# A change to a kernel

A Trainium2 kernel in Tile for eight cores. Each change is traced through the code before it is run; then its result is given, and at the end why.

## The inputs

From the reference program:

~~~python
kernel_name = 'mk_conv_preact_d1_conv_nchw64_r2_faa51e'
_drawn_inputs = setup_float32
def setup_float32(seed: int=0):
    np.random.seed(seed)
    _w = jnp.asarray
    def _rec_inputs():
        import jax
        import jax.numpy as jnp
        _gk = jax.random.key(0)
        x = 7.22e-05 + 1 * jax.random.normal(jax.random.fold_in(_gk, 1), (32, 32, 32, 32), jnp.float32)
        return x
    x = _rec_inputs()
    def _L0_conv_setup():
        import jax, jax.numpy as jnp
        import numpy as np
        PS = 8
        E = 8
        def patchify(x, ps):
            B, C, h, w = x.shape
            nv, nh = (h // ps, w // ps)
            xp = jnp.pad(x, ((0, 0), (0, 0), (1, 1), (1, 1)))
            k = ps + 2
            iv = jnp.arange(nv)[:, None] * ps + jnp.arange(k)[None, :]
            ih = jnp.arange(nh)[:, None] * ps + jnp.arange(k)[None, :]
            win = xp[:, :, iv[:, None, :, None], ih[None, :, None, :]]
            return win.reshape(B * nv * nh, C, k, k)
        def unpatchify(y, h, w, ps):
            y = y[:, :, 1:-1, 1:-1]
            nv, nh = (h // ps, w // ps)
            C = y.shape[1]
            p = y.reshape(-1, C, nv * nh, ps * ps)
            B = p.shape[0]
            p = p.transpose(0, 1, 3, 2)
            p = p.reshape(B, C, ps, ps, nv, nh)
            p = p.transpose(0, 1, 4, 2, 5, 3)
            return p.reshape(B, C, h, w)
        key = jax.random.key(0)
        k1, k2, k3 = jax.random.split(key, 3)
        C = 32
        x = jax.random.normal(k1, (32, C, 32, 32), dtype=jnp.float32)
        Wg = jax.random.normal(k2, (C, E), dtype=jnp.float32) * 0.05
        bg = jnp.zeros((E,), dtype=jnp.float32)
        Wexp = jax.random.normal(k3, (E, C, C, 3, 3), dtype=jnp.float32) * 0.05
        bexp = jnp.zeros((E, C), dtype=jnp.float32)
        return {'x': x, 'Wg': Wg, 'bg': bg, 'Wexp': Wexp, 'bexp': bexp}
    _L0_conv_all = _L0_conv_setup()
    _L0_conv_in = {k: v for k, v in _L0_conv_all.items() if k in ('Wg', 'bg', 'Wexp', 'bexp')}
    del _L0_conv_all
    return {'x': x, 'L0_conv_Wg': _L0_conv_in['Wg'], 'L0_conv_bg': _L0_conv_in['bg'], 'L0_conv_Wexp': _L0_conv_in['Wexp'], 'L0_conv_bexp': _L0_conv_in['bexp']}
def setup_float32(seed=0):
    import zlib
    import numpy as np
    out = dict(_drawn_inputs(seed))
    spreads = {'L0_conv_bg': (0.0, 0.1), 'L0_conv_bexp': (0.0, 0.8)}
    factors = {}
    for name, (base, spread) in spreads.items():
        noise = np.random.default_rng([zlib.crc32(name.encode()), seed]).standard_normal(out[name].shape)
        drawn = base * np.exp(spread * noise) if base else spread * noise
        out[name] = jnp.asarray(drawn.astype(out[name].dtype))
    for name, factor in factors.items():
        out[name] = (out[name] * factor).astype(out[name].dtype)
    return out
def setup_inputs():
    return {k: jnp.asarray(v).astype(jnp.bfloat16) for k, v in setup_float32(0).items()}
~~~

## The kernel

This version passes the check below.

~~~python
import numpy as np
import ml_dtypes
import concourse.tile as tile
import concourse.bass as bass
from concourse import mybir
from concourse.libnrt import (
    PhysicalAddress,
    get_dma_mask_from_physical,
    logical_to_physical_core_id,
)
BF = mybir.dt.bfloat16
F32 = mybir.dt.float32
A = mybir.AluOpType
AF = mybir.ActivationFunctionType
AX = mybir.AxisListType
def input_shard_spec():
    return {"x": (("core_a", "core_b", "hbm"), None, None, None)}
def _consts():
    eye = np.eye(128, dtype=np.float32)
    c8 = np.zeros((128, 8), np.float32)
    ind = np.zeros((128, 8, 5, 5), np.float32)
    seln = np.zeros((128, 2, 100), np.float32)
    dmask = np.zeros((128, 2, 25), np.float32)
    cnt = np.zeros((128, 5, 5), np.float32)
    for p in range(128):
        c8[p, p % 8] = 1.0
        for k in range(8):
            h, w = (128 * k + p) // 32, (128 * k + p) % 32
            for nv in range(5):
                for nh in range(5):
                    if 8 * nv - 1 <= h <= 8 * nv + 8 and 8 * nh - 1 <= w <= 8 * nh + 8:
                        ind[p, k, nv, nh] = 1.0
        b, c0 = p // 32, p % 32
        for n0 in range(25):
            m = 25 * c0 + n0
            dn = m // 32 - (25 * c0) // 32
            dmask[p, dn, n0] = 0.01
            seln[p, dn, 4 * (m // 32) + b] = 1.0
    cnt[:] = ind.sum(axis=(0, 1))[None]
    tie = np.tile(np.arange(8, 0, -1, dtype=np.float32), (128, 1))
    perm = np.zeros((128, 128), np.float32)
    for k in range(2):
        for b in range(4):
            for c in range(16):
                perm[32 * b + 16 * k + c, 64 * k + 16 * b + c] = 1.0
    cb = np.concatenate([eye, c8, ind.reshape(128, 200), perm], axis=1)
    cf = np.concatenate(
        [seln.reshape(128, 200), cnt.reshape(128, 25), dmask.reshape(128, 50), tie], axis=1
    )
    return cb.astype(ml_dtypes.bfloat16), cf.astype(np.float32)
def kernel(tc, ins, outs):
    nc = tc.nc
    x, wexp, bexp = ins["x"], ins["L0_conv_Wexp"], ins["L0_conv_bexp"]
    wg, bg = ins["L0_conv_Wg"], ins["L0_conv_bg"]
    out = outs[0]
    cb_np, cf_np = _consts()
    cbd = nc.inline_tensor(cb_np, name="cbd")
    cfd = nc.inline_tensor(cf_np, name="cfd")
    V, S, G, T = nc.vector, nc.scalar, nc.gpsimd, nc.tensor
    D = nc.dram_tensor("win_scratch", [800, 400], BF)
    D2 = nc.dram_tensor("wg_scratch", [3200, 8], BF)
    E = mybir.EngineType
    with (
        tc.sbuf_pool(name="sb", bufs=1) as sb,
        tc.psum_pool(name="pc", bufs=8) as pc,
        tc.manual_schedule(engines={E.PE, E.Activation, E.DVE, E.Pool, E.SP}),
    ):
        def bank():
            return pc.tile([128, 512], F32, name="ps")
        xt = sb.tile([128, 1024], BF, name="xt")
        cb = sb.tile([128, 464], BF, name="cb")
        cf = sb.tile([128, 283], F32, name="cf")
        wt = sb.tile([128, 576], BF, name="wt")
        wgs = sb.tile([128, 25, 8], BF, name="wgs")
        bgr = sb.tile([100, 8], BF, name="bgr")
        bm = sb.tile([64, 32], BF, name="bm")
        xw = sb.tile([128, 5, 5, 10, 10], BF, name="xw")
        wv = wexp.rearrange("e co ci kh kw -> (e co ci kh kw)").rearrange(
            "(ec r f) -> r ec f", r=2, f=576
        )
        eps = sb.tile([128, 1], F32, name="eps")
        V.memset(eps[:], 1e-5)
        for k in range(2):
            nc.sync.dma_start(
                out=xt[:, 512 * k:512 * k + 512],
                in_=x.rearrange("b c h w -> (b c) (h w)")[:, 512 * k:512 * k + 512],
            )
        nc.scalar.dma_start(
            out=D2[:, :].rearrange("(n c) e -> n (c e)", n=100),
            in_=wg[:, :].rearrange("c e -> (c e)").unsqueeze(0).to_broadcast([100, 256]),
        )
        nc.scalar.dma_start(out=cb[:], in_=cbd[:, :])
        nc.sync.dma_start(out=cf[:], in_=cfd[:, :])
        G.memset(bm[:], 0.0)
        G.memset(xw[:].rearrange("p v h r c -> p (v h r c)"), 0.0)
        nc.sync.dma_start(out=wgs[:], in_=D2[:, :].rearrange("(p n) e -> p n e", n=25))
        for r in range(2):
            nc.sync.dma_start(out=wt[64 * r:64 * r + 64, :], in_=wv[r])
        nc.sync.dma_start(out=bgr[:], in_=bg[:].unsqueeze(0).to_broadcast([100, 8]))
        nc.sync.dma_start(out=bm[0:64:8, :], in_=bexp[:, :])
        eye = cb[:, 0:128]
        c8 = cb[:, 128:136]
        ind = cb[:, 136:336].rearrange("p (k n) -> p k n", k=8)
        perm = cb[:, 336:464]
        seln = cf[:, 0:200].rearrange("p (d n) -> p d n", d=2)
        cnt = cf[:, 200:225]
        dmask = cf[:, 225:275].rearrange("p (d n) -> p d n", d=2)
        tie = cf[0:100, 275:283]
        warm = sb.tile([128, 2], F32, name="warm")
        S.activation(warm[:, 0:1], eps[:], AF.Sqrt)
        xT = sb.tile([128, 8, 128], BF, name="xT")
        st = sb.tile([128, 2, 6], F32, name="st")
        mv = sb.tile([128, 2], F32, name="mv")
        sd = sb.tile([128, 1], F32, name="sd")
        rs = sb.tile([128, 1], F32, name="rs")
        nmr = sb.tile([128, 1], F32, name="nmr")
        q = sb.tile([128, 25], F32, name="q")
        xps = []
        for k2 in range(2):
            ps = bank()
            xps.append(ps)
            for k in range(4):
                kk = 4 * k2 + k
                T.matmul(
                    ps[:, 128 * k:128 * k + 128], xt[:, 128 * kk:128 * kk + 128], eye,
                    start=(k == 0), stop=(k == 3), skip_group_check=True,
                )
        for k in range(2):
            V.bn_stats(out=st[:, k, :], in_=xt[:, 512 * k:512 * k + 512])
        V.bn_aggr(out=mv[:], in_=st[:])
        def xt_evac(k2):
            S.activation(
                xT[:, 4 * k2:4 * k2 + 4, :],
                xps[k2][:].rearrange("p (k m) -> p k m", k=4),
                AF.Copy,
            )
        xt_evac(0)
        S.activation(sd[:], mv[:, 1:2], AF.Sqrt, bias=eps[:])
        xt_evac(1)
        V.tensor_scalar(out=q[:], in0=cnt, scalar1=mv[:, 0:1], scalar2=None, op0=A.mult)
        V.reciprocal(rs[:], sd[:])
        V.tensor_scalar(
            out=nmr[:], in0=mv[:, 0:1], scalar1=rs[:], scalar2=-1.0, op0=A.mult, op1=A.mult
        )
        Fp = bank()
        for k in range(8):
            T.matmul(Fp[:, 0:25], xT[:, k, :], ind[:, k, :], start=(k == 0), stop=(k == 7))
        xv = xt[:].rearrange("p (v r h j) -> p v h r j", v=4, r=8, h=4)
        def norm(eng, o_, i_):
            eng.tensor_scalar(
                out=o_, in0=i_, scalar1=mv[:, 0:1], scalar2=rs[:], op0=A.subtract, op1=A.mult
            )
        G_halo = (xw[:, 0:4, 0:3, 1:9, 9], xv[:, :, 1:4, :, 0])
        norm(G, *G_halo)
        for nv in range(2):
            norm(V, xw[:, nv, 0:4, 1:9, 1:9], xv[:, nv])
        for nv in range(2, 4):
            S.activation(
                xw[:, nv, 0:4, 1:9, 1:9], xv[:, nv], AF.Identity, bias=nmr[:], scale=rs[:]
            )
        norm(V, xw[:, 0:4, 1:5, 1:9, 0], xv[:, :, :, :, 7])
        V.tensor_copy(xw[:, 1:5, :, 0, :], xw[:, 0:4, :, 8, :])
        S.activation(xw[:, 0:3, :, 9, :], xw[:, 1:4, :, 1, :], AF.Copy)
        S.activation(warm[:, 1:2], sd[:], AF.Exp)
        Z = sb.tile([96, 25, 4, 10, 10], BF, name="Z")
        Dw = D[:, :].rearrange("(c n) (b f) -> b c n f", n=25, b=4)
        Dr = D[:, :].rearrange("(n c) f -> c n f", c=32)
        for k, (c0, c1) in enumerate(((0, 17), (17, 32))):
            for b in range(4):
                eng = nc.sync if b % 2 == 0 else nc.gpsimd
                eng.dma_start(
                    out=Dw[b, c0:c1],
                    in_=xw[32 * b + c0:32 * b + c1].rearrange("p v h r c -> p (v h) (r c)"),
                )
        for n0, n1 in ((0, 13), (13, 25)):
            for kh in range(3):
                nc.sync.dma_start(
                    out=Z[32 * kh:32 * kh + 32, n0:n1].rearrange("p n b r c -> p n (b r c)")[
                        :, :, 0:380
                    ],
                    in_=Dr[:, n0:n1, 10 * kh:10 * kh + 380],
                )
        Fc = sb.tile([128, 25], F32, name="Fc")
        V.tensor_tensor(out=Fc[:], in0=Fp[:, 0:25], in1=q[:], op=A.subtract)
        Fm = sb.tile([128, 2, 25], F32, name="Fm")
        V.scalar_tensor_tensor(
            out=Fm[:], in0=Fc[:].unsqueeze(1).to_broadcast([128, 2, 25]), scalar=rs[:],
            in1=dmask, op0=A.mult, op1=A.mult,
        )
        pr1 = sb.tile([128, 2, 8, 25], F32, name="pr1")
        V.tensor_tensor(
            out=pr1[:],
            in0=Fm[:].unsqueeze(2).to_broadcast([128, 2, 8, 25]),
            in1=wgs[:].rearrange("p n e -> p e n").unsqueeze(1).to_broadcast([128, 2, 8, 25]),
            op=A.mult,
        )
        pr2 = sb.tile([128, 2, 8], F32, name="pr2")
        V.tensor_reduce(out=pr2[:], in_=pr1[:], axis=AX.X, op=A.add)
        lgp = bank()
        for d in range(2):
            T.matmul(
                lgp[0:100, 0:8], seln[:, d, :], pr2[:, d, :], start=(d == 0), stop=(d == 1)
            )
        lg = sb.tile([100, 8], F32, name="lg")
        V.tensor_tensor(out=lg[:], in0=lgp[0:100, 0:8], in1=bgr[:], op=A.add)
        mx = sb.tile([100, 1], F32, name="mx")
        V.tensor_reduce(out=mx[:], in_=lg[:], axis=AX.X, op=A.max)
        d_ = sb.tile([100, 8], F32, name="d_")
        V.tensor_scalar(out=d_[:], in0=lg[:], scalar1=mx[:], scalar2=None, op0=A.subtract)
        eq = sb.tile([100, 8], F32, name="eq")
        V.scalar_tensor_tensor(
            out=eq[:], in0=d_[:], scalar=0.0, in1=tie, op0=A.is_ge, op1=A.mult
        )
        m2 = sb.tile([100, 1], F32, name="m2")
        V.tensor_reduce(out=m2[:], in_=eq[:], axis=AX.X, op=A.max)
        ohr = sb.tile([100, 2, 8, 8], BF, name="ohr")
        V.tensor_scalar(
            out=ohr[:],
            in0=eq[:].unsqueeze(1).unsqueeze(3).to_broadcast([100, 2, 8, 8]),
            scalar1=m2[:], scalar2=None, op0=A.is_equal,
        )
        ex = sb.tile([100, 8], F32, name="ex")
        sm = sb.tile([100, 1], F32, name="sm")
        S.activation(ex[:], d_[:], AF.Exp, accum_out=sm[:])
        pr = sb.tile([100, 1], F32, name="pr")
        V.reciprocal(pr[:], sm[:])
        dg = sb.tile([100, 100], BF, name="dg")
        S.activation(dg[:], eye[0:100, 0:100], AF.Copy, scale=pr[:])
        ohp = bank()
        T.matmul(ohp[:, 0:100], ohr[:].rearrange("p r e c -> p (r e c)"), dg[:])
        oh = sb.tile([128, 100], BF, name="oh")
        S.activation(oh[:], ohp[:, 0:100], AF.Copy)
        PR = ((0, 52), (52, 100))
        BD = []
        for k, (p0, p1_) in enumerate(PR):
            t = sb.tile([128, 8, p1_ - p0], BF, name=f"BD{k}")
            BD.append(t)
        def block_diag(k):
            p0, p1_ = PR[k]
            n_ = p1_ - p0
            V.tensor_tensor(
                out=BD[k][:],
                in0=ohp[:, p0:p1_].unsqueeze(1).to_broadcast([128, 8, n_]),
                in1=c8.unsqueeze(2).to_broadcast([128, 8, n_]),
                op=A.mult,
            )
        WS = [
            sb.tile([96, 3, 32, p1_ - p0], BF, name=f"WS{k}") for k, (p0, p1_) in enumerate(PR)
        ]
        Y = sb.tile([128, 2, 832], BF, name="Y")
        YT = sb.tile([128, 2, 2, 400], BF, name="YT")
        recv = sb.tile([128, 2, 2, 8, 256], BF, name="recv")
        alt = [0]
        def select(k, kw):
            np_ = PR[k][1] - PR[k][0]
            for qq in range(2):
                pss = [bank() for _ in range(2)]
                for kh in range(3):
                    for r in range(2):
                        o = qq * 288 + kh * 3 + kw
                        T.matmul(
                            pss[r][32 * kh:32 * kh + 32, 0:8 * np_],
                            wt[64 * r:64 * r + 64, o:o + 280:9],
                            BD[k][64 * r:64 * r + 64, :, :],
                            start=True, stop=True, skip_group_check=True,
                            tile_position=(64 * r, 32 * kh),
                        )
                for r in range(2):
                    src = pss[r][0:96, 0:8 * np_].rearrange("p (c n) -> p c n", c=8)
                    dst = WS[k][:, kw, :, :].rearrange("p (c s) n -> p s c n", s=4)[
                        :, 2 * r + qq
                    ]
                    if alt[0] % 9 in (0, 2, 4, 6, 8):
                        S.activation(dst, src, AF.Copy)
                    else:
                        V.tensor_copy(dst, src)
                    alt[0] += 1
        def slots(k):
            base = 13 * k
            ls = [
                [(base + 4 * g + j, b, j) for j in range(4)] for g in range(3) for b in range(4)
            ]
            if k == 0:
                ls.append([(12, b, b) for b in range(4)])
            return ls
        Bs = sb.tile([128, 25], F32, name="Bs")
        def bias():
            Bp = bank()
            for k in range(2):
                for j in range(4):
                    T.matmul(
                        Bp[32 * j:32 * j + 32, 13 * k:13 * k + 12],
                        bm[:],
                        oh[0:64, 52 * k:52 * k + 48].rearrange(
                            "p (g j b) -> p j g b", g=3, j=4
                        )[:, j],
                        start=True, stop=True, skip_group_check=True,
                    )
            for j in range(4):
                T.matmul(
                    Bp[32 * j:32 * j + 32, 12:13], bm[:], oh[0:64, 48 + j:49 + j],
                    start=True, stop=True, skip_group_check=True,
                )
            V.tensor_copy(Bs[:], Bp[:, 0:25])
        yps = {}
        def conv(k, g):
            sl = slots(k)[4 * g:4 * g + 4]
            if g % 2 == 0:
                yps[k, g // 2] = bank()
            yp = yps[k, g // 2]
            o = 256 * (g % 2)
            w = 64 * len(sl)
            for i, ps_ in enumerate(sl):
                for kw in range(3):
                    for n, b, lane in ps_:
                        T.matmul(
                            yp[32 * lane:32 * lane + 32, o + 64 * i:o + 64 * i + 64],
                            WS[k][:, kw, :, 4 * n + b - PR[k][0]],
                            Z[:, n, b, 0:8, kw:kw + 8],
                            start=(kw == 0), stop=(kw == 2), skip_group_check=True,
                            tile_position=(0, 32 * lane),
                        )
            s0 = 13 * k + 4 * g
            if len(sl) == 1:
                S.activation(
                    Y[:, k, 768:832], yp[:, o:o + 64], AF.Identity, bias=Bs[:, s0:s0 + 1]
                )
                return
            V.tensor_tensor(
                out=Y[:, k, 256 * g:256 * g + w].rearrange("p (g f) -> p g f", f=64),
                in0=yp[:, o:o + w].rearrange("p (g f) -> p g f", f=64),
                in1=Bs[:, s0:s0 + len(sl)].unsqueeze(2).to_broadcast([128, len(sl), 64]),
                op=A.add,
            )
        tps = {}
        def turn(k, g):
            if g == 0:
                tps[k] = [bank(), bank()]
            for b in range(4):
                o, bl = 64 * (b // 2), b % 2
                tp = tps[k][bl]
                if g == 3:
                    l = slice(32 * b, 32 * b + 32)
                    T.matmul(
                        tp[o:o + 64, 384:416], Y[l, 0, 768:832], eye[l, l],
                        start=True, stop=True, skip_group_check=True,
                        tile_position=(32 * b, o),
                    )
                    continue
                T.matmul(
                    tp[o:o + 64, 128 * g:128 * g + 128],
                    Y[:, k, 64 * (4 * g + b):64 * (4 * g + b) + 64],
                    eye,
                    start=True, stop=True, skip_group_check=True,
                )
        def turn_out(k):
            tp = tps[k]
            lo, w = (0, 400) if k == 0 else (16, 384)
            S.activation(YT[:, k, 0, lo:lo + w], tp[0][:, 0:w], AF.Relu)
            V.tensor_scalar(
                out=YT[:, k, 1, lo:lo + w], in0=tp[1][:, 0:w], scalar1=0.0, scalar2=None,
                op0=A.max,
            )
            if k == 0:
                for bl in range(2):
                    S.activation(YT[:, 1, bl, 0:16], tp[bl][:, 400:416], AF.Relu)
        fps = {}
        def resid(k):
            fp = fps[k] = bank()
            for v in range(4):
                for bh in range(2):
                    o = 64 * k + 32 * bh
                    T.matmul(
                        fp[32 * v:32 * v + 32, 256 * bh:256 * bh + 256], perm[:, o:o + 32],
                        xt[:, 256 * v:256 * v + 256],
                        start=(bh == 0), stop=False, skip_group_check=True,
                    )
        def fin(k):
            fp = fps[k]
            for nh in range(4):
                for v in range(4):
                    n = 5 * v + nh
                    T.matmul(
                        fp[32 * v:32 * v + 32, :].rearrange(
                            "p (b i m j) -> p m b i j", b=2, i=8, m=4
                        )[:, nh],
                        YT[:, k, :, :].rearrange("p b m -> p (b m)")[:, n:n + 776:25],
                        eye,
                        start=False, stop=(nh == 3), skip_group_check=True,
                    )
            V.tensor_copy(recv[:, k, 0, 0, :], fp[:, 0:256])
            S.activation(recv[:, k, 1, 0, :], fp[:, 256:512], AF.Copy)
        with tc.collective(
            replica_groups=[list(range(8))], shared_outs=[recv[:]], sems=4
        ) as cc:
            block_diag(0)
            block_diag(1)
            select(0, 0)
            select(0, 1)
            select(0, 2)
            bias()
            select(1, 0)
            resid(0)
            for g in range(4):
                conv(0, g)
            select(1, 1)
            select(1, 2)
            for g in range(4):
                turn(0, g)
            turn_out(0)
            conv(1, 0)
            fin(0)
            resid(1)
            conv(1, 1)
            conv(1, 2)
            for g in range(3):
                turn(1, g)
            turn_out(1)
            fin(1)
            for arm in tc.SwitchCoreId([E.Pool], n=512):
                r = arm.logical % 8
                base = arm.logical - r
                if r == 0:
                    cc.wait_entry_barrier(synchronizes=[])
                    continue
                tgt = logical_to_physical_core_id(base, arm.node_id_4 & 1, trn_type="TRN2")
                mask = get_dma_mask_from_physical(arm.pa.phys, tgt)
                pa = PhysicalAddress.from_phys(tgt)
                for k in range(2):
                    for bh in range(2):
                        cc.remote_dma(
                            recv[:, k, bh, r, :], recv[:, k, bh, 0, :],
                            remote_sem=cc.sems[2 * k + bh],
                            pid=pa.pnc, routing_id=pa.rid, dma_engine_mask=mask,
                        )
            ov = out.rearrange(
                "(r h l) (k c) (v i) w -> k h v l c r (i w)", r=8, h=2, l=2, k=2, v=4
            )
            qs = [nc.sync, nc.scalar, nc.gpsimd]
            i = 0
            for arm in tc.SwitchCoreId([E.Pool, E.SP, E.Activation], n=512):
                if arm.logical % 8 != 0:
                    continue
                for k in range(2):
                    for bh in range(2):
                        cc.wait_inc(
                            cc.sems[2 * k + bh], 16 * 3 + 8 * 4, acquire=[recv[:, k, bh]]
                        )
                        for v in range(4):
                            for l in range(2):
                                p0 = 32 * v + 16 * l
                                qs[i % 3].dma_start(
                                    out=ov[k, bh, v, l], in_=recv[p0:p0 + 16, k, bh, :, :]
                                )
                                i += 1
~~~

## The check

Each version is built for the chip and then run in the instruction-level simulator with its race detector on. The run must end, and the outputs must be finite and agree with the reference within bounds. A version can fail by a data race, a semaphore race, a deadlock, NaN or inf, wrong values, a read of memory that it has not written, or a refusal by the build. The simulator fills memory that was never written with NaN and refuses most reads of bytes that still belong to an earlier tile. Tile gives a tile its slot at its first write; tiles of one tag take their slots in the order in which the code first writes them, while other ready work may be reordered; a deadlock over slots is found when the kernel is built.

## Change 1, to the kernel above

~~~diff
--- before.py
+++ after.py
@@ -38,12 +38,7 @@
             seln[p, dn, 4 * (m // 32) + b] = 1.0
     cnt[:] = ind.sum(axis=(0, 1))[None]
     tie = np.tile(np.arange(8, 0, -1, dtype=np.float32), (128, 1))
-    perm = np.zeros((128, 128), np.float32)
-    for k in range(2):
-        for b in range(4):
-            for c in range(16):
-                perm[32 * b + 16 * k + c, 64 * k + 16 * b + c] = 1.0
-    cb = np.concatenate([eye, c8, ind.reshape(128, 200), perm], axis=1)
+    cb = np.concatenate([eye, c8, ind.reshape(128, 200)], axis=1)
     cf = np.concatenate(
         [seln.reshape(128, 200), cnt.reshape(128, 25), dmask.reshape(128, 50), tie], axis=1
     )
@@ -68,7 +63,7 @@
         def bank():
             return pc.tile([128, 512], F32, name="ps")
         xt = sb.tile([128, 1024], BF, name="xt")
-        cb = sb.tile([128, 464], BF, name="cb")
+        cb = sb.tile([128, 336], BF, name="cb")
         cf = sb.tile([128, 283], F32, name="cf")
         wt = sb.tile([128, 576], BF, name="wt")
         wgs = sb.tile([128, 25, 8], BF, name="wgs")
@@ -85,23 +80,27 @@
                 out=xt[:, 512 * k:512 * k + 512],
                 in_=x.rearrange("b c h w -> (b c) (h w)")[:, 512 * k:512 * k + 512],
             )
-        nc.scalar.dma_start(
+        nc.sync.dma_start(out=cb[:], in_=cbd[:, :])
+        nc.sync.dma_start(
             out=D2[:, :].rearrange("(n c) e -> n (c e)", n=100),
             in_=wg[:, :].rearrange("c e -> (c e)").unsqueeze(0).to_broadcast([100, 256]),
         )
-        nc.scalar.dma_start(out=cb[:], in_=cbd[:, :])
         nc.sync.dma_start(out=cf[:], in_=cfd[:, :])
         G.memset(bm[:], 0.0)
         G.memset(xw[:].rearrange("p v h r c -> p (v h r c)"), 0.0)
-        nc.sync.dma_start(out=wgs[:], in_=D2[:, :].rearrange("(p n) e -> p n e", n=25))
         for r in range(2):
             nc.sync.dma_start(out=wt[64 * r:64 * r + 64, :], in_=wv[r])
-        nc.sync.dma_start(out=bgr[:], in_=bg[:].unsqueeze(0).to_broadcast([100, 8]))
-        nc.sync.dma_start(out=bm[0:64:8, :], in_=bexp[:, :])
+        nc.sync.dma_start(out=wgs[:], in_=D2[:, :].rearrange("(p n) e -> p n e", n=25))
+        nc.gpsimd.dma_start(out=bgr[:], in_=bg[:].unsqueeze(0).to_broadcast([100, 8]))
+        nc.gpsimd.dma_start(out=bm[0:64:8, :], in_=bexp[:, :])
+        xr = sb.tile([128, 2, 2, 256], BF, name="xr")
+        xrv = x.rearrange("(h l) (k c) (v i) w -> k l (c v) h (i w)", l=2, k=2, v=4)
+        for k in range(2):
+            for l in range(2):
+                nc.gpsimd.dma_start(out=xr[64 * l:64 * l + 64, k], in_=xrv[k, l])
         eye = cb[:, 0:128]
         c8 = cb[:, 128:136]
         ind = cb[:, 136:336].rearrange("p (k n) -> p k n", k=8)
-        perm = cb[:, 336:464]
         seln = cf[:, 0:200].rearrange("p (d n) -> p d n", d=2)
         cnt = cf[:, 200:225]
         dmask = cf[:, 225:275].rearrange("p (d n) -> p d n", d=2)
@@ -134,10 +133,8 @@
                 xps[k2][:].rearrange("p (k m) -> p k m", k=4),
                 AF.Copy,
             )
+        S.activation(sd[:], mv[:, 1:2], AF.Sqrt, bias=eps[:])
         xt_evac(0)
-        S.activation(sd[:], mv[:, 1:2], AF.Sqrt, bias=eps[:])
-        xt_evac(1)
-        V.tensor_scalar(out=q[:], in0=cnt, scalar1=mv[:, 0:1], scalar2=None, op0=A.mult)
         V.reciprocal(rs[:], sd[:])
         V.tensor_scalar(
             out=nmr[:], in0=mv[:, 0:1], scalar1=rs[:], scalar2=-1.0, op0=A.mult, op1=A.mult
@@ -152,22 +149,21 @@
             )
         G_halo = (xw[:, 0:4, 0:3, 1:9, 9], xv[:, :, 1:4, :, 0])
         norm(G, *G_halo)
-        for nv in range(2):
+        for nv in range(3):
             norm(V, xw[:, nv, 0:4, 1:9, 1:9], xv[:, nv])
-        for nv in range(2, 4):
-            S.activation(
-                xw[:, nv, 0:4, 1:9, 1:9], xv[:, nv], AF.Identity, bias=nmr[:], scale=rs[:]
-            )
+        S.activation(xw[:, 3, 0:4, 1:9, 1:9], xv[:, 3], AF.Identity, bias=nmr[:], scale=rs[:])
+        xt_evac(1)
         norm(V, xw[:, 0:4, 1:5, 1:9, 0], xv[:, :, :, :, 7])
         V.tensor_copy(xw[:, 1:5, :, 0, :], xw[:, 0:4, :, 8, :])
         S.activation(xw[:, 0:3, :, 9, :], xw[:, 1:4, :, 1, :], AF.Copy)
+        V.tensor_scalar(out=q[:], in0=cnt, scalar1=mv[:, 0:1], scalar2=None, op0=A.mult)
         S.activation(warm[:, 1:2], sd[:], AF.Exp)
         Z = sb.tile([96, 25, 4, 10, 10], BF, name="Z")
         Dw = D[:, :].rearrange("(c n) (b f) -> b c n f", n=25, b=4)
         Dr = D[:, :].rearrange("(n c) f -> c n f", c=32)
         for k, (c0, c1) in enumerate(((0, 17), (17, 32))):
             for b in range(4):
-                eng = nc.sync if b % 2 == 0 else nc.gpsimd
+                eng = nc.sync
                 eng.dma_start(
                     out=Dw[b, c0:c1],
                     in_=xw[32 * b + c0:32 * b + c1].rearrange("p v h r c -> p (v h) (r c)"),
@@ -205,25 +201,25 @@
         V.tensor_tensor(out=lg[:], in0=lgp[0:100, 0:8], in1=bgr[:], op=A.add)
         mx = sb.tile([100, 1], F32, name="mx")
         V.tensor_reduce(out=mx[:], in_=lg[:], axis=AX.X, op=A.max)
-        d_ = sb.tile([100, 8], F32, name="d_")
-        V.tensor_scalar(out=d_[:], in0=lg[:], scalar1=mx[:], scalar2=None, op0=A.subtract)
+        nmx = sb.tile([100, 1], F32, name="nmx")
+        S.activation(nmx[:], mx[:], AF.Copy, scale=-1.0)
+        ex = sb.tile([100, 8], F32, name="ex")
+        sm = sb.tile([100, 1], F32, name="sm")
+        S.activation(ex[:], lg[:], AF.Exp, bias=nmx[:], accum_out=sm[:])
         eq = sb.tile([100, 8], F32, name="eq")
         V.scalar_tensor_tensor(
-            out=eq[:], in0=d_[:], scalar=0.0, in1=tie, op0=A.is_ge, op1=A.mult
+            out=eq[:], in0=lg[:], scalar=mx[:], in1=tie, op0=A.is_ge, op1=A.mult
         )
         m2 = sb.tile([100, 1], F32, name="m2")
         V.tensor_reduce(out=m2[:], in_=eq[:], axis=AX.X, op=A.max)
+        pr = sb.tile([100, 1], F32, name="pr")
+        V.reciprocal(pr[:], sm[:])
         ohr = sb.tile([100, 2, 8, 8], BF, name="ohr")
         V.tensor_scalar(
             out=ohr[:],
             in0=eq[:].unsqueeze(1).unsqueeze(3).to_broadcast([100, 2, 8, 8]),
             scalar1=m2[:], scalar2=None, op0=A.is_equal,
         )
-        ex = sb.tile([100, 8], F32, name="ex")
-        sm = sb.tile([100, 1], F32, name="sm")
-        S.activation(ex[:], d_[:], AF.Exp, accum_out=sm[:])
-        pr = sb.tile([100, 1], F32, name="pr")
-        V.reciprocal(pr[:], sm[:])
         dg = sb.tile([100, 100], BF, name="dg")
         S.activation(dg[:], eye[0:100, 0:100], AF.Copy, scale=pr[:])
         ohp = bank()
@@ -248,7 +244,7 @@
             sb.tile([96, 3, 32, p1_ - p0], BF, name=f"WS{k}") for k, (p0, p1_) in enumerate(PR)
         ]
         Y = sb.tile([128, 2, 832], BF, name="Y")
-        YT = sb.tile([128, 2, 2, 400], BF, name="YT")
+        YT = sb.tile([128, 2, 2, 256], BF, name="YT")
         recv = sb.tile([128, 2, 2, 8, 256], BF, name="recv")
         alt = [0]
         def select(k, kw):
@@ -333,58 +329,56 @@
                 op=A.add,
             )
         tps = {}
+        def turn_12(k):
+            for b in range(4):
+                o, bl = 64 * (b // 2), b % 2
+                l = 32 * b
+                c = 384 if k == 0 else 0
+                T.matmul(
+                    tps[k][bl][o:o + 64, c:c + 16], Y[l:l + 32, 0, 768:832],
+                    eye[l:l + 32, l + 16 * k:l + 16 * k + 16],
+                    start=True, stop=True, skip_group_check=True,
+                    tile_position=(l, o),
+                )
         def turn(k, g):
             if g == 0:
                 tps[k] = [bank(), bank()]
             for b in range(4):
                 o, bl = 64 * (b // 2), b % 2
-                tp = tps[k][bl]
-                if g == 3:
-                    l = slice(32 * b, 32 * b + 32)
-                    T.matmul(
-                        tp[o:o + 64, 384:416], Y[l, 0, 768:832], eye[l, l],
-                        start=True, stop=True, skip_group_check=True,
-                        tile_position=(32 * b, o),
-                    )
-                    continue
+                c = 128 * g + 16 * k
                 T.matmul(
-                    tp[o:o + 64, 128 * g:128 * g + 128],
+                    tps[k][bl][o:o + 64, c:c + 128],
                     Y[:, k, 64 * (4 * g + b):64 * (4 * g + b) + 64],
                     eye,
                     start=True, stop=True, skip_group_check=True,
                 )
         def turn_out(k):
-            tp = tps[k]
-            lo, w = (0, 400) if k == 0 else (16, 384)
-            S.activation(YT[:, k, 0, lo:lo + w], tp[0][:, 0:w], AF.Relu)
-            V.tensor_scalar(
-                out=YT[:, k, 1, lo:lo + w], in0=tp[1][:, 0:w], scalar1=0.0, scalar2=None,
-                op0=A.max,
-            )
-            if k == 0:
-                for bl in range(2):
-                    S.activation(YT[:, 1, bl, 0:16], tp[bl][:, 400:416], AF.Relu)
+            turn_12(k)
+            for bl in range(2):
+                dst = YT[:, k, bl, :].rearrange("p (c v n) -> p c v n", c=16, v=4)
+                src = tps[k][bl][:, 0:400].rearrange("p (c v n) -> p c v n", c=16, v=5)[
+                    :, :, 0:4, 0:4
+                ]
+                if bl == 0:
+                    S.activation(dst, src, AF.Relu)
+                else:
+                    V.tensor_scalar(out=dst, in0=src, scalar1=0.0, scalar2=None, op0=A.max)
         fps = {}
         def resid(k):
             fp = fps[k] = bank()
-            for v in range(4):
-                for bh in range(2):
-                    o = 64 * k + 32 * bh
-                    T.matmul(
-                        fp[32 * v:32 * v + 32, 256 * bh:256 * bh + 256], perm[:, o:o + 32],
-                        xt[:, 256 * v:256 * v + 256],
-                        start=(bh == 0), stop=False, skip_group_check=True,
-                    )
+            T.matmul(
+                fp[:], eye, xr[:, k].rearrange("p h f -> p (h f)"),
+                start=True, stop=False, skip_group_check=True,
+            )
         def fin(k):
             fp = fps[k]
             for nh in range(4):
-                for v in range(4):
-                    n = 5 * v + nh
+                for bl in range(2):
                     T.matmul(
-                        fp[32 * v:32 * v + 32, :].rearrange(
+                        fp[64 * bl:64 * bl + 64, :].rearrange(
                             "p (b i m j) -> p m b i j", b=2, i=8, m=4
                         )[:, nh],
-                        YT[:, k, :, :].rearrange("p b m -> p (b m)")[:, n:n + 776:25],
+                        YT[:, k, bl, nh::4],
                         eye,
                         start=False, stop=(nh == 3), skip_group_check=True,
                     )
@@ -395,17 +389,15 @@
         ) as cc:
             block_diag(0)
             block_diag(1)
-            select(0, 0)
-            select(0, 1)
-            select(0, 2)
+            for kw in range(3):
+                select(0, kw)
             bias()
-            select(1, 0)
+            for kw in range(3):
+                select(1, kw)
             resid(0)
             for g in range(4):
                 conv(0, g)
-            select(1, 1)
-            select(1, 2)
-            for g in range(4):
+            for g in range(3):
                 turn(0, g)
             turn_out(0)
             conv(1, 0)
@@ -434,10 +426,8 @@
                             pid=pa.pnc, routing_id=pa.rid, dma_engine_mask=mask,
                         )
             ov = out.rearrange(
-                "(r h l) (k c) (v i) w -> k h v l c r (i w)", r=8, h=2, l=2, k=2, v=4
-            )
-            qs = [nc.sync, nc.scalar, nc.gpsimd]
-            i = 0
+                "(r h l) (k c) (v i) w -> k h l (c v) r (i w)", r=8, h=2, l=2, k=2, v=4
+            )
             for arm in tc.SwitchCoreId([E.Pool, E.SP, E.Activation], n=512):
                 if arm.logical % 8 != 0:
                     continue
@@ -446,10 +436,7 @@
                         cc.wait_inc(
                             cc.sems[2 * k + bh], 16 * 3 + 8 * 4, acquire=[recv[:, k, bh]]
                         )
-                        for v in range(4):
-                            for l in range(2):
-                                p0 = 32 * v + 16 * l
-                                qs[i % 3].dma_start(
-                                    out=ov[k, bh, v, l], in_=recv[p0:p0 + 16, k, bh, :, :]
-                                )
-                                i += 1
+                        for l in range(2):
+                            (nc.sync, nc.scalar)[l].dma_start(
+                                out=ov[k, bh, l], in_=recv[64 * l:64 * l + 64, k, bh, :, :]
+                            )
~~~

### Trace

1. Hunks in order.
- `_consts` drops `perm`; `cb` shrinks to [128, 336].
- Loads: `cbd` and the D2 write move to the SP queue; `wgs` follows `wt`; `bgr` and `bm` go to the Pool queue; new tile `xr` [128,2,2,256] gets four Pool DMAs.
- The order of `sd` and `xt_evac(0)` swaps; `xt_evac(1)` and `q` leave this place.
- V normalises nv 0..2, S nv 3; `xt_evac(1)` lands after S's nv 3, `q` after the halo copies; all Dw writes go on SP.
- Softmax: `d_` goes, `nmx` comes, `eq` compares `lg` with `mx`.
- `YT` narrows to 256; `turn_12` replaces the g == 3 arm; `turn_out`, `resid` and `fin` are re-indexed.
- Call order: the selects are grouped, `turn(0, 3)` goes.
- Output: `ov` groups (c v), two DMAs per (k, bh).

2. `cb` width: eye 128 + c8 8 + ind 200 = 336. The slices end at 336, and `perm = cb[:, 336:464]` is removed with its only reader, the old `resid`. Closed.

3. Loads. Does `wgs` still follow the D2 write? The write `out=D2[:, :]...` is traced before the read `in_=D2[:, :]...`, so a dependency on the DRAM tensor has the right direction. Sharing the SP queue would not order them (the Trainium skill's DMA page says that a later DMA on one queue can read stale data), so the ordering rests on the generated semaphore. `bm[0:64:8]` is written after `G.memset(bm[:], 0.0)` in program order, and `bgr` is written before the `lg` add.

4. `xr`: `xrv` is k l (c v) h (i w). The c stride is 1024 and v is 4 × 256 = 1024, so (c v) merges; (i w) is contiguous. For k=0, l=0 it gives [64, 2, 256] into `xr[0:64, 0]`; for k=1, l=1 into `xr[64:128, 1]`. All 128 partitions and both k are filled. The dtype is BF on both sides. Legal.

5. The evacuation order. `xps[0]` and `xps[1]` are filled first by PE. The unchanged lines between the two hunks matter here. In the after version the text runs:
`S.activation(sd[:], ...)`, `xt_evac(0)`, `V.reciprocal`, `nmr`, then
`Fp = bank()` with `for k in range(8): T.matmul(Fp[:, 0:25], xT[:, k, :], ind[:, k, :], ...)`, then `xv`, `norm`, `G_halo`, the three V norms, S on nv 3, and only then `xt_evac(1)`.
Did the `Fp` loop move? The hunk at old 134 covers lines 134 to 143 and ends inside the `nmr` call. The hunk at old 152 begins at the closing parenthesis inside `norm`. Old lines 144 to 151 hold the end of `nmr`, `Fp = bank()`, the loop, `xv` and the head of `norm`. They are shifted by −3 on both sides (143→140, 152→149), so they did not move.

6. By hand: `xt_evac(0)` writes `xT[:, 0:4, :]`. Trips k=0..3 read `xT[:, 0..3, :]`, which is written. Trip k=4 reads `xT[:, 4, :]`, and trip k=7 reads `xT[:, 7, :]`. Who has written `xT[:, 4:8, :]` by then? The only writer is `xT[:, 4 * k2:4 * k2 + 4, :]` with k2=1, called later. Could the order be rescued at run time? Dependencies are taken from the traced order, so the pair is a read followed by a write: the evacuation waits for the matmul, and never the reverse. `tc.manual_schedule` names PE and Activation as well. The tile `xT` has bufs=1 and one use, so no earlier contents of that name exist. Trips 4..7 therefore read 4 × 128 columns that were never written.

7. Where it leads: the NaN fill enters `Fp[:, 0:25]` through the accumulation, then `Fc`, `Fm`, `pr1`, `pr2`, `lg`, and with it the gate. This is certain on every schedule. It is a read of unwritten SBUF first, NaN downstream second.

8. `q` moved: it is written after the halo copies, and its reader `Fc` comes later still. Closed. The nv 3 norm on S has `nmr` and `rs` before it. The Dw writes read `xw` after all its writers in the text.

9. Softmax: `nmx = -mx` through Copy with scale, then `Exp(lg + nmx)` with `accum_out`. That is the old exponent. `eq`: `lg >= mx` times `tie` gives the same set as `d_ >= 0`. The operands are [100, 1] scalars, legal.

10. `turn`: k=0 writes columns 128g .. 128g+128, so 0..383, and `turn_12(0)` writes 384..399 from `eye[l:l+32, l:l+16]`. k=1 writes 16..399, and `turn_12(1)` writes 0..15 with channels 16..31 of slot 12. Each is 400 columns = 25 × 16. In each bank b and b+2 cover o=0 and o=64, so all partitions are written before `turn_out` reads 0:400. A `start=True` clears bits, not data, by the Trainium skill's PSUM page, and no accumulation follows there.

11. `turn_out` keeps v, n in 0..3 of 5, so `YT` column is 16c+4v+n. `YT[:, k, bl, nh::4]` gives 64 columns (c v), landing on partitions 64·bl. That is the layout of `xr` and of `ov`'s (c v). `resid` sets the bits of all 512 columns on all quadrants, and `fin` then adds. The values agree with the old mapping.

12. Output: `recv[64 * l:64 * l + 64, k, bh]` is [64, 8, 256], and `ov[k, bh, l]` is [64, 8, 256]. The wait total 16·3 + 8·4 is untouched, as are the remote DMAs. Pool remains an arm of the switch that waits and issues nothing, with no unmet count in the printed lines.

13. Weighing: every re-indexing checked closes. The moved `xt_evac(1)` does not: four of the eight `Fp` matmuls are traced before the only write of their operand, on every schedule. The forecast is a stop on reading never-written `xT` bytes. A report of the resulting NaN is the nearest alternative.

Verdict before the run: it reads memory that it has not written, or goes out of bounds (chance of passing: 3 in 100).

### Result

The version read memory that it had not written, or went out of bounds.

~~~text
concourse.bass_interp.WorkerFailure: Worker process crashed during simulation: 1 (exit code 1), 2 (exit code 1), 3 (exit code 1), 4 (exit code 1), 5 (exit code 1), 6 (exit code 1), 7 (exit code 1), 8 (exit code 1)
Worker 1 raised RuntimeError: Attempt to read data for sbuf tensor xT_131 (id: 17) accessed memory that's uninitialized
(The other workers' errors are in this exception's `raised`, and on stderr.)
~~~

## Trying a fix

Step 6 found this fault: the message's sbuf tensor `xT_131` is the tile `xT`, and trips 4..7 of the `Fp` loop read `xT[:, 4:8, :]` ahead of `xt_evac(1)`. Moving the loop below that call supplies the order and keeps the late evacuation.

~~~diff
--- before.py
+++ after.py
@@ -140,7 +140,4 @@
             out=nmr[:], in0=mv[:, 0:1], scalar1=rs[:], scalar2=-1.0, op0=A.mult, op1=A.mult
         )
-        Fp = bank()
-        for k in range(8):
-            T.matmul(Fp[:, 0:25], xT[:, k, :], ind[:, k, :], start=(k == 0), stop=(k == 7))
         xv = xt[:].rearrange("p (v r h j) -> p v h r j", v=4, r=8, h=4)
         def norm(eng, o_, i_):
@@ -154,4 +151,7 @@
         S.activation(xw[:, 3, 0:4, 1:9, 1:9], xv[:, 3], AF.Identity, bias=nmr[:], scale=rs[:])
         xt_evac(1)
+        Fp = bank()
+        for k in range(8):
+            T.matmul(Fp[:, 0:25], xT[:, k, :], ind[:, k, :], start=(k == 0), stop=(k == 7))
         norm(V, xw[:, 0:4, 1:5, 1:9, 0], xv[:, :, :, :, 7])
         V.tensor_copy(xw[:, 1:5, :, 0, :], xw[:, 0:4, :, 8, :])
~~~

Both halves of `xT` are now written before the eight matmuls, and `Fc` still reads `Fp` after them. `Fp` stays the third `bank()` written, after `xps` and before `lgp`, so the slot order and the count of 8 banks are unchanged. No matmul lies between the old and new places. The remaining risk is a second fault in the re-indexed `turn_12`, `fin` or output DMAs, which the crash hid; their arithmetic closes by hand. Chance of passing: 88 in 100.

The patched version passed the check.

The run confirms that with both halves of `xT` written first, the changed kernel passes; the patched version was not run on a chip. The patch cures the fault and keeps the change whole. The price is that trips 4..7 wait for an evacuation queued behind S's work on nv 3. The other place to mend is `xt_evac(1)`, called above the loop as before, which would give up its delay.

## Why change 1 failed

The deciding rule comes from the stated check: memory must be written before it is read. Tile takes its dependencies from the traced order, so a read traced before its only write gets no wait on that write. In the kernel before the change, both `xt_evac` calls stood above the `Fp` loop, which protected all eight trips.

The simulator's check stopped the run here. The code gives PE no order after the evacuation, so without that stop the loop would multiply whatever SBUF held and feed wrong gate logits (not run).

The trace in hindsight. Step 6 decided it, once step 5 had used the hunk offsets to show that the `Fp` loop had not moved. One clause of step 12 is false: it has Pool waiting in the last switch. Here `cc.wait_inc` only declares that the semaphore will gain a count and holds no engine; the output DMAs on the SP and Activation queues, which read the `recv` slices named in `acquire=`, wait for it. The verdict does not rest on that clause.

Recounted: `cb` is 128 + 8 + 200 = 336; blocks 4 to 7 are four of eight; `turn` for k=1 ends at 16 + 256 + 128 = 400.

Since the patched version passes with `xr`, `turn_12`, the new `YT` and the output DMAs untouched, the pass also shows that the check finds no fault in the changes that steps 3, 4 and 8 to 12 cover. Step 7's downstream NaN was not reached: the read itself stopped the run.

To carry over. When a producer call is moved later in a Tile kernel, find every reader that needs the data it writes, including readers in unchanged lines between the hunks, and check that each is still traced after the write.
